# A change to a kernel

A Trainium2 kernel in raw Bass. Each change is traced through the code before it is run; then its result is given, and at the end why.

## The inputs

From the reference program:

~~~python
kernel_name = 'mk_macaron_d1_jaxref_r8_261d13'
~~~

The reference program's inputs, by name, type and shape:

~~~text
L0_attn_resid: float32 [4, 1024, 128]
L0_attn_W_Q: float32 [128, 16, 64]
L0_attn_W_K: float32 [128, 16, 64]
L0_attn_W_V: float32 [128, 16, 64]
L0_attn_W_out: float32 [64, 16, 128]
L0_attn_b_out: float32 [128]
L0_ffn_wqkv: float32 [2, 128, 1536]
L0_ffn_q_scale: float32 [2, 64]
L0_ffn_k_scale: float32 [2, 64]
L0_ffn_wo: float32 [2, 512, 128]
L0_ffn_ln_g: float32 [2, 128]
L0_ffn_ln_b: float32 [2, 128]
L0_ffn_w1: float32 [2, 128, 682]
L0_ffn_b1: float32 [2, 682]
L0_ffn_w2: float32 [2, 341, 128]
L0_ffn_b2: float32 [2, 128]
~~~

## The kernel

This version passes the check below. Parts that the changes do not touch are left out, as marked.

~~~python
from contextlib import ExitStack
import concourse.bass as bass
from concourse import mybir
F32 = mybir.dt.float32
BF16 = mybir.dt.bfloat16
F32R = mybir.dt.float32r
ACT = mybir.ActivationFunctionType
ALU = mybir.AluOpType
AX = mybir.AxisListType
P = 128
BANK = 512
GROUP = BANK // P
# ... lines 13 to 15 left out
def build_program(nc, x_in, wq_t, wk_t, wv, w_out, b_out, wqkv, qk_scale, wo, ln_g, ln_b,
                  w1, b1, w2, b2, rot_cos, rot_sin, local_mask, not_first, causal_mask, identity,
                  out):
    B, TOKENS, DIM = x_in.shape
    T = TOKENS // P
    DEPTH, _, INNER3 = wqkv.shape
    INNER = INNER3 // 3
    DH = qk_scale.shape[3]
    HEADS = INNER // DH
    PAIRS = HEADS // 2
    HID = w2.shape[1]
    HC = (HID + P - 1) // P
    HROWS = [min(P, HID - P * j) for j in range(HC)]
    NT = DEPTH * T
    W = P // 2
    AH = wq_t.shape[1]
    ADH = wq_t.shape[0]
    APAIRS = AH // 2
    CAUSAL_SCALE = float(ADH) ** -0.5
    assert DIM == P and DH == W and ADH == W and B * P == BANK and INNER == BANK
    with ExitStack() as ctx:
        def sb(name, shape, dt=F32, at=ctx):
            return at.enter_context(nc.sbuf_tensor(name, shape, dt))
# ... lines 39 to 41 left out
        ident = sb("ident", [P, P])
# ... lines 43 to 75 left out
        xn = sb("xn", [P, T, P])
        local = ExitStack()
        y = sb("y", [P, B, NT, P], at=local)
        h_hi = sb("h_hi", [P, 2, B, P + 4], F32R, at=local)
# ... lines 80 to 87 left out
        v_cur = sb("v_cur", [P, B, INNER], at=local)
# ... lines 89 to 104 left out
        xn_parts = sb("xn_parts", [P, 2, T * P], F32R, at=causal)
        m_sb = sb("m_sb", [P, 2, APAIRS, 2, P], F32R, at=causal)
        wv_hi = sb("wv_hi", [P, AH * ADH], F32R, at=causal)
        wv_lo = sb("wv_lo", [P, AH * ADH], F32R, at=causal)
# ... lines 109 to 125 left out
        ps_v = bank("ps_v")
        ps_t = bank("ps_t")
        ps_s = bank("ps_s", 2)
        ps_w = bank("ps_w")
# ... lines 130 to 137 left out
        names = """
            ln_stats ln_aggr ln_veps ln_rstd ln_out
            wqkv_hi wqkv_ready w1_hi w1_ready b1_folded b1_ready
            zeroed row_zeroed turned_in h_hi h_ready
            qk_made squared rot_cos rot_sin rotated summed clamped powered scaled
            q_turned k_turned q_ready k_ready s_made max_ready exp_done inverted
            p_lo_turned p_hi_turned pt_lo pt_hi v_made v_ready z_made z_normed z_turned z_ready
            o_made y1_ready
# ... lines 146 to 152 stand in the diff
        v_own = [sem(f"v_own{b}") for b in range(B)]
        v_prev = [sem(f"v_prev{b}") for b in range(B)]
        def wait(eng, s, n):
            if not isinstance(n, int) or n > 0:
                eng.wait_ge(s, n)
# ... lines 158 to 161 left out
        NU = NT * B
# ... lines 163 to 171 left out
        def unit(v):
            return 0 <= v < NU
        def tile(m):
            return 0 <= m < NT
        def pe_stack(pe, p):
            U, N = NU * p, NT * p
            def turn_in(i):
                if i < T:
                    pe.wait_ge(S["ln_out"], T * p + i + 1)
                else:
                    pe.wait_ge(S["y2_done"], N + i - T + 1)
                for b in range(B):
                    mm = pe.transpose(ps_w[:, P * b:P * b + P], y[:, b, i, :], ident[:])
                mm.then_inc(S["turned_in"], 1)
# ... lines 186 to 195 left out
            for s in range(-1, SLOTS):
                i, k = divmod(s, B)
                lay = min(i, NT - 1) // T
                def project(dst, c_, b):
                    cols = slice(INNER * c_, INNER * c_ + INNER)
                    for n, (part_h, part_w) in enumerate(PARTS):
                        mm = pe.matmul(dst, (h_hi, h_lo)[part_h][:, i % 2, b, 0:P],
                                       (wqkv_hi, wqkv_lo)[part_w][:, lay, cols],
                                       start=(n == 0), stop=(n == len(PARTS) - 1))
                    return mm
# ... lines 206 to 216 left out
                def project_v():
                    wait(pe, S["v_ready"], U + s)
                    project(ps_v[:, :], 2, k).then_inc(S["v_made"], 1)
# ... lines 220 to 239 left out
                def project_out(v):
                    pe.wait_ge(S["z_ready"], U + v + 1)
                    for j in range(PAIRS):
                        mm = pe.matmul(ps_z[:, 0:P], z_t[:, j, :], wo_sb[:, v // B // T, j, :],
                                       start=(j == 0), stop=(j == PAIRS - 1))
                    mm.then_inc(S["o_made"], 1)
# ... lines 246 to 278 left out
                def values(v):
                    m, b = v // B, v % B
                    wait(pe, S["y1_ready"], U + v)
                    pe.wait_ge(S["v_ready"], U + v + 1)
                    pe.wait_ge(v_own[b], 16 * (N + m + 1))
                    wait(pe, v_prev[b], 16 * ((NT - 1) * p + m))
                    pe.wait_ge(S["pt_lo"], U + v + 1)
                    pe.wait_ge(S["pt_hi"], U + v + 1)
                    for h in range(HEADS):
                        for w in range(2):
                            mm = pe.matmul(ps_z[W * w:W * w + W, DH * h:DH * h + DH],
                                           probs_t[:, slot(h), W * w:W * w + W],
                                           (v_mix, v_cur)[w][:, b, DH * h:DH * h + DH],
                                           start=True, stop=True, skip_group_check=True)
                    mm.then_inc(S["z_made"], 1)
                def turn_z(v):
                    pe.wait_ge(S["z_normed"], U + v + 1)
                    for j in range(PAIRS):
                        mm = pe.transpose(ps_z[:, P * j:P * j + P], z_n[:, 2 * j:2 * j + 2, :], ident[:])
                    mm.then_inc(S["z_turned"], 1)
                def narrow(m):
                    pe.wait_ge(S["u_done"], HC * (N + m) + HC)
                    for b in range(B):
                        for j in range(HC):
                            rows = HROWS[j] + (j == HC - 1)
                            mm = pe.matmul(ps_t[:, P * b:P * b + P], u_t[0:rows, j, P * b:P * b + P],
                                           w2_sb[0:rows, m // T, j, :], start=(j == 0), stop=(j == HC - 1))
                    mm.then_inc(S["w2_made"], 1)
                def turn_hidden(m):
                    pe.wait_ge(S["hn_ready"], N + m + 1)
                    for b in range(B):
                        mm = pe.transpose(ps_t[:, P * b:P * b + P], hn[:, b, :], ident[:])
                    mm.then_inc(S["hn_turned"], 1)
                def widen(m, j):
                    if j == 0:
                        pe.wait_ge(S["hn_ready_t"], N + m + 1)
                        if m % T == 0:
                            pe.wait_ge(S["w1_ready"], DEPTH)
                        if p == 0 and m == NT - 1:
                            pe.wait_ge(S["ca_z_ready"], 1)
# ... lines 319 to 323 left out
                    for c_, dst in enumerate(wide_banks(j)):
                        cols = slice(HID * c_ + P * j, HID * c_ + P * j + HROWS[j])
                        for n, (part_h, part_w) in enumerate(PARTS):
                            mm = pe.matmul(dst[0:HROWS[j], :], (w1_hi, w1_lo)[part_w][:, m // T, cols],
                                           (hn_hi, hn_lo)[part_h][:, :],
                                           start=(n == 0), stop=(n == len(PARTS) - 1))
                    mm.then_inc(S["gv_made"], 1)
                def turn_heads():
                    pe.wait_ge(wqk_loaded, 16 * 4)
# ... lines 333 to 339 stand in the diff
                if unit(s):
                    project_qk()
                turn_banks_free()
                if unit(s - 2):
# ... lines 344 to 377 left out
        def wide_banks(j):
            return ((ps_qk[:, 0:BANK], ps_qk[:, BANK:2 * BANK]), (ps_t, ps_w),
                    (ps_s[:, 0:BANK], ps_s[:, BANK:2 * BANK]))[j]
        def act_stack(act, p):
            U, N = NU * p, NT * p
            sc = nc.scalar
            def place_tile(i):
# ... lines 385 to 391 stand in the diff
                        e = sc.copy(part[W:P, par, :, 0], part[W:P, 1 - par, :, P])
                    else:
                        e = sc.activation(part[W:P, par, :, 0], src[W:P, :, 0], ACT.Copy, scale=0.0)
                e.then_inc(S["h_hi"], 1)
            def split_rest():
                act.wait_ge(const_loaded, CONSTS)
                for lay in range(1, DEPTH):
                    for c_ in range(3):
                        cols = slice(INNER * c_, INNER * c_ + INNER)
# ... lines 401 to 405 left out
            for s in range(-1, SLOTS):
                i, k = divmod(s, B)
                def square():
                    act.wait_ge(S["qk_made"], U + s + 1)
                    wait(act, S["summed"], U + s)
                    sc.activation(sq[:, :, :, :], ps_qk[:, :], ACT.Square).then_inc(S["squared"], 1)
# ... lines 412 to 417 left out
                def p_out(v):
                    act.wait_ge(S["p_lo_turned"], U + v + 1)
                    sc.copy(probs_t[:, 0:GROUP, :], ps_t[:, :]).then_inc(S["pt_lo"], 1)
                    act.wait_ge(S["p_hi_turned"], U + v + 1)
                    sc.copy(probs_t[:, GROUP:HEADS, :], ps_w[:, :]).then_inc(S["pt_hi"], 1)
                def exponentials(v, half):
                    if half == 0:
                        act.wait_ge(S["max_ready"], U + v + 1)
                        wait(act, S["inverted"], U + v - 1)
                    for h in range(GROUP * half, GROUP * half + GROUP):
                        e = sc.activation(probs[:, h, :], ps_s[:, P * h:P * h + P], ACT.Exp,
# ... lines 429 to 440 stand in the diff
                def gelu(m, j):
                    act.wait_ge(S["gv_made"], HC * (N + m) + j + 1)
                    if j == 0:
                        wait(act, S["w2_made"], N + m)
                    sc.activation(u_t[0:HROWS[j], j, :], wide_banks(j)[1][0:HROWS[j], :], ACT.Gelu,
                                  bias=b1_col[0:HROWS[j], m // T, 1, j:j + 1]).then_inc(S["gelu_done"], 1)
                def z_out(v):
                    act.wait_ge(S["z_turned"], U + v + 1)
                    sc.copy(z_t[:, :, :], ps_z[:, :].rearrange("p (j t) -> p j t", j=PAIRS))\
                      .then_inc(S["z_ready"], 1)
                def heads_out():
                    act.wait_ge(S["m_made"], AH - 3)
                    for g, done in enumerate(("m_hi", "m_hi", "ca_pt_act", "ca_exp")):
                        src = (ps_qk, ps_s)[g // 2][:, BANK * (g % 2):BANK * (g % 2) + BANK]
                        sc.copy(m_sb[:, g // 2, GROUP * (g % 2):GROUP * (g % 2) + GROUP, 0, :],
                                src.rearrange("p (h k) -> p h k", h=GROUP)).then_inc(S[done], 1)
# ... lines 457 to 466 stand in the diff
                    exponentials(s - 2, 0)
                if k == 1 and tile(i - 2):
                    hidden_out(i - 2)
                if k == 2 and tile(i + 1):
# ... lines 471 to 478 stand in the diff
                if wide:
                    sc.activation(warm[:, 0:1], eps_t[:, 0:1], ACT.Gelu)
                    gelu(i - 2, 0)
                    gelu(i - 2, 1)
                if unit(s - 3):
                    z_out(s - 3)
                if wide:
                    gelu(i - 2, 2)
                    sc.activation(warm[:, 1:2], eps_t[:, 0:1], ACT.Exp)
                if p == 0 and s == NU + 4:
                    heads_out()
# ... lines 490 to 497 stand in the diff
            v.tensor_copy(ident_bf[:, :], ident[:, :])
            v.tensor_copy(cmask[:, :, :], probs[:, 3:5, :])
            v.tensor_copy(half_ident[:, :, :], probs[:, 5:7, :])
            v.tensor_copy(lmask[:, :, :], probs[:, 0:3, :]).then_inc(masks_ready, 1)
            dve.wait_ge(masks_ready, 1)
        def scale_tables(dve, lay):
            v = nc.vector
            half, tiles = DH // 2, slice(lay * T, lay * T + T)
# ... lines 506 to 513 left out
        def split_wqkv(dve, lay):
            for c_ in range(3):
                cols = slice(INNER * c_, INNER * c_ + INNER)
                dve.wait_ge(S["wqkv_hi"], 3 * lay + c_ + 1)
                nc.vector.tensor_tensor(wqkv_lo[:, lay, cols], raw_wqkv(lay, c_),
                                        wqkv_hi[:, lay, cols], ALU.subtract).then_inc(S["wqkv_ready"], 1)
        def split_w1(dve):
# ... lines 521 to 526 left out
            for lay in range(DEPTH):
                dve.wait_ge(S["w1_hi"], lay + 1)
                v.scalar_tensor_tensor(w1_lo[:, lay, :], raw_w1(lay), g_col[:, lay:lay + 1],
                                       w1_hi[:, lay, :], ALU.mult, ALU.subtract).then_inc(S["w1_ready"], 1)
# ... lines 531 to 548 left out
        def pool_enter(pool, p, t):
# ... lines 550 to 558 left out
            for b in range(B):
                st = g.tensor_scalar(y[:, b, t, :], x[:, b, t, :], ln_mv[:, b, 0:1], ln_rs[:, b:b + 1],
                                     ALU.subtract, ALU.mult)
            st.then_inc(S["ln_out"], 1)
        def dve_stack(dve, p):
            v = nc.vector
            U, N = NU * p, NT * p
# ... lines 566 to 574 stand in the diff
                    dve.wait_ge(S["exp_done"], U + u + 1)
                    wait(dve, S["z_normed"], U + u)
                    v.reciprocal(rinv[:, :], rsum[:, u % 2, :]).then_inc(S["inverted"], 1)
                def q_out(u):
                    dve.wait_ge(S["q_turned"], U + u + 1)
                    v.tensor_copy(q_t[:, u % 2, :, :], ps_t[:, :].rearrange("p (j t) -> p j t", j=PAIRS))\
                     .then_inc(S["q_ready"], 1)
# ... lines 582 to 587 left out
                def rotate_sin():
                    wait(dve, S["rotated"], U + s)
                    half = DH // 2
                    src = ps_qk[:, :].rearrange("p (c h d) -> p c h d", c=2, h=HEADS)
# ... lines 592 to 609 left out
                def row_max(u):
                    dve.wait_ge(S["s_made"], U + u + 1)
                    wait(dve, S["exp_done"], U + u - 1)
                    v.tensor_reduce(nmax[:, u % 2, :], ps_s[:, :].rearrange("p (h c) -> p h c", h=HEADS),
                                    AX.X, ALU.max, negate=True).then_inc(S["max_ready"], 1)
# ... lines 615 to 622 left out
                def hidden_stats(m):
                    dve.wait_ge(S["h2_copied"], h2_count(p, m))
                    dve.wait_ge(S["row_zeroed"], DEPTH * p + m // T + 1)
                    wait(dve, S["hn_ready"], N + m)
                    for b in range(B):
                        st = v.bn_stats(stats[:, b, :], h2[:, b, :])
                    st.then_inc(S["c_stats"], 1)
                    dve.wait_ge(S["c_stats"], N + m + 1)
                    v.memset(spare[:, :], 0.0)
                    for b in range(B):
                        st = v.bn_aggr(mv[:, b, :], stats[:, b, :])
                    st.then_inc(S["c_agg"], 1)
# ... lines 635 to 651 left out
                def finish_tile(m):
                    t = into(m)
                    dve.wait_ge(S["y2_done"], N + m + 1)
# ... lines 655 to 665 left out
                def heads_rest():
                    for g, (ready, n, done) in enumerate((("m_hi", 1, "ca_x_added"), ("m_hi", 2, "ca_pt_dve"),
                                                          ("ca_pt_act", 1, "m_lo"), ("ca_exp", 1, "ca_z_ready"))):
                        dve.wait_ge(S[ready], n)
                        src = (ps_qk, ps_s)[g // 2][:, BANK * (g % 2):BANK * (g % 2) + BANK]
                        pairs = slice(GROUP * (g % 2), GROUP * (g % 2) + GROUP)
                        v.tensor_tensor(m_sb[:, g // 2, pairs, 1, :], src.rearrange("p (h k) -> p h k", h=GROUP),
                                        m_sb[:, g // 2, pairs, 0, :], ALU.subtract).then_inc(S[done], 1)
# ... lines 674 to 677 left out
                        scale_tables(dve, 0)
                    continue
                if unit(s - 3):
# ... lines 681 to 696 stand in the diff
                    hidden_rest(i - 2)
                if k == 2 and tile(i + 1):
                    place_rest(i + 1)
                if unit(s):
# ... lines 701 to 713 left out
                if p == 0 and s == NU + 5:
                    dve.wait_ge(S["wv_hi"], 1)
                    v.tensor_tensor(wv_lo[:, :], wv_raw, wv_hi[:, :], ALU.subtract).then_inc(S["wv_lo"], 1)
# ... lines 717 to 729 left out
        def pool_stack(pool, p):
            g = nc.gpsimd
            U, N = NU * p, NT * p
            for s in range(SLOTS):
# ... lines 734 to 783 left out
                if k == 2 and tile(i - 1) and (i - 1) % T == 0:
                    if p == 0:
                        pool.wait_ge(S["wqkv_ready"], 3 * DEPTH)
                    wait(pool, S["hn_ready"], N + i - 1)
                    pool.wait_ge(S["scaled"], U + s + 1)
                    g.memset(h2[0:1, :, W:P], 0.0).then_inc(S["row_zeroed"], 1)
                    pool.wait_ge(S["row_zeroed"], DEPTH * p + (i - 1) // T + 1)
        HALF = T // 2
        UNITS = 2 * T
# ... lines 793 to 800 left out
            return CAUSAL_SCALE if g < 2 else 1.0
        def start_bank(g):
            return (ps_s[:, 0:BANK], ps_s[:, BANK:2 * BANK], ps_v, ps_t, ps_w, ps_z,
# ... lines 804 to 827 stand in the diff
                    pe.wait_ge(S["ca_exp"], 1 + UNITS * n + 2 * (i - 1))
                elif tail:
                    pe.wait_ge(S["ca_exp"], 1 + UNITS * n)
# ... lines 831 to 840 left out
                for half in range(2):
                    for h in range(2):
                        r = slice(W * h, W * h + W)
                        mm = pe.matmul((ps_qk, ps_s)[h][:, at + P * i:at + P * i + P], half_ident[r, half, :],
                                       cmask[r, half, :], start=False, stop=(half == 1), skip_group_check=True)
                        if half:
                            mm.then_inc(S["ca_s"], 1)
            def turn(n, i, h):
                pe.wait_ge(S["ca_exp"], 1 + UNITS * n + 2 * i + h + 1)
                for g in range(groups(i)):
                    k = groups_before(i, h, g)
                    dst, read = ((ps_v, "ca_pt_dve"), (ps_t, "ca_pt_act"))[k % 2]
                    pe.wait_ge(S[read], 1 + EV * n + k // 2)
                    for kt in range(GROUP * g, min(i + 1, GROUP * g + GROUP)):
# ... lines 855 to 866 stand in the diff
                    for h in range(2):
                        mm = pe.matmul(ps_z[W * h:W * h + W, P * (i % HALF):P * (i % HALF) + P],
                                       va[:, pair // 2 % 2, kt, P * (pair % 2) + W * h:P * (pair % 2) + W * h + W], ca_pt[:, i % 2, h, kt, :],
                                       start=(kt == 0), stop=(kt == i), skip_group_check=True)
                mm.then_inc(S["ca_pv"], 1)
            def spread_inverses(n, half):
                pe.wait_ge(S["ca_rinv_ready"], 2 * n + half + 1)
                for i in range(HALF * half, HALF * half + HALF):
                    mm = pe.transpose(ps_w[:, P * (i % HALF):P * (i % HALF) + P],
                                      ca_rinv[:, i % HALF, :, :], ident[:])
                mm.then_inc(S["ca_r_made"], 1)
            def project_out(n, pair, half):
                pe.wait_ge(S["ca_z_ready"], 1 + 2 * n + half + 1)
                for i in range(HALF):
                    mm = pe.matmul(ps_w[:, P * i:P * i + P], ca_z[:, P * i:P * i + P],
                                   wout_sb[:, pair, :], start=True, stop=True)
                mm.then_inc(S["ca_o"], 1)
            def project(pair, g, dst=ps_w):
                for m, (part_m, part_x) in enumerate(PARTS):
                    mm = pe.matmul(dst[:, 0:BANK], m_sb[:, g // 2, pair, part_m, :],
                                   xn_parts[:, part_x, BANK * (g % 2):BANK * (g % 2) + BANK],
# ... lines 888 to 956 stand in the diff
                    pe.wait_ge(S["ca_x_added"], 1 + 2 * n)
                spread_inverses(n, 0)
# ... lines 959 to 993 stand in the diff
            def evacuate(n, i, h):
                for g in range(groups(i)):
                    k = groups_before(i, h, g)
                    if k % 2:
                        act.wait_ge(S["ca_pt"], 2 * EV * n + k + 1)
# ... lines 999 to 1031 stand in the diff
                exponential(n, par, 2, 1)
                if tail:
                    spread_out(n - 1, 1)
                evacuate(n, 1, 0)
                evacuate(n, 1, 1)
                exponential(n, par, 3, 0)
                exponential(n, par, 3, 1)
# ... lines 1039 to 1058 stand in the diff
            def q_rest(n, par, g, src=ps_w):
                dve.wait_ge(S["ca_q_hi"], 4 * n + g + 1)
                cols = slice(BANK * (g % 2), BANK * (g % 2) + BANK)
                v.scalar_tensor_tensor(qm[:, par, g // 2, 1, cols], src[:, 0:BANK], part_scale(g),
                                       qm[:, par, g // 2, 0, cols], ALU.mult, ALU.subtract)\
                 .then_inc(S["ca_q_ready"], 1)
            def evacuate(n, i, h):
                for g in range(groups(i)):
                    k = groups_before(i, h, g)
                    if k % 2 == 0:
                        dve.wait_ge(S["ca_pt"], 2 * EV * n + k + 1)
# ... lines 1070 to 1077 stand in the diff
                dve.wait_ge(S["ca_exp"], 1 + UNITS * n + UNITS // 2 * (half + 1))
                wait(dve, S["ca_r_made"], 1 + 2 * n + half)
                v.reciprocal(ca_inv[:, :, :], ca_rsum[:, par, HALF * half:HALF * half + HALF, :])\
                 .then_inc(S["ca_inverted"], 1)
                dve.wait_ge(S["ca_inverted"], 2 * n + half + 1)
                v.tensor_copy(ca_rinv[:, :, :, :], ca_inv[:, :, :].unsqueeze(3).broadcast_to([P, HALF, 2, W]))\
                 .then_inc(S["ca_rinv_ready"], 1)
            def z_out(n, half):
# ... lines 1086 to 1119 stand in the diff
                evacuate(n, 0, 0)
                evacuate(n, 0, 1)
                if tail:
                    z_out(n - 1, 1)
                row_max(n, par, 3, 0)
                row_max(n, par, 3, 1)
# ... lines 1126 to 1132 stand in the diff
                    q_rest(n + 1, 1 - par, 0)
                row_max(n, par, 4, 0)
                row_max(n, par, 4, 1)
                evacuate(n, 3, 0)
                evacuate(n, 3, 1)
                invert(n, par, 0)
# ... lines 1139 to 1146 stand in the diff
                    q_rest(n + 1, 1 - par, 2)
# ... lines 1148 to 1177 stand in the diff
                    st.then_inc(S["ca_xn"], 1)
                pool.wait_ge(S["ca_xn"], b + 1)
                g.tensor_tensor(x[:, b, :, :], x[:, b, :, :], bout_row[:, :].unsqueeze(1).broadcast_to([P, T, P]),
# ... lines 1181 to 1183 left out
        def load_rest(sp):
# ... lines 1185 to 1192 left out
            for dst, src in masks:
                sp.dma_start(dst, src).then_inc(mask_loaded, 16)
# ... lines 1195 to 1204 left out
            for dst, src in rest:
                sp.dma_start(dst, src).then_inc(const_loaded, 16)
        def sp_stack(sp, p):
            U, N = NU * p, NT * p
# ... lines 1209 to 1341 left out
    pair = lambda a, b: np.concatenate([a, b], axis=1)
# ... lines 1343 to 1346 left out
    own, before = np.where(j <= i, 0.0, MASKED), np.where(j >= i, 0.0, MASKED)
# ... lines 1348 to 1385 left out
~~~

## The check

Each version is built for the chip and then run in the instruction-level simulator with its race detector on. The run must end, and the outputs must be finite and agree with the reference within bounds. A version can fail by a data race, a semaphore race, a deadlock, NaN or inf, wrong values, a read of memory that it has not written, or a refusal by the build. The simulator fills memory that was never written with NaN and refuses most reads of bytes that still belong to an earlier tile. The race detector takes semaphore waits and drains, with what follows from them, as order. Queue order serves between TensorE's matmuls and transposes, except in the row-tile case below; on another engine it does not order a compute instruction's write after an earlier compute instruction's read, whatever the distance. It also counts as data races, when nothing orders them, two engines on one PSUM bank and 32-partition quadrant, reads included; two matmuls from different row tiles of one tiling mode into one bank and quadrant; and two Pool instructions in which different Q7 cores both read or both write the same 16 partitions, the cores being counted from each operand's start partition. A wait on an engine's compute instruction covers its earlier compute instructions. Most reads of SBUF or PSUM bytes last written under another tensor's name are refused, padding included.

## Change 1, to the kernel above

~~~diff
--- before.py
+++ after.py
@@ -146,7 +146,7 @@
             h2_copied c_stats c_agg c_eps c_rstd hn_ready hn_turned hn_hi hn_ready_t
             gv_made gelu_done u_done w2_made y2_done
             m_made m_hi m_lo wv_hi wv_lo ca_stats ca_aggr ca_veps ca_rstd ca_xn ca_bias
-            ca_turned ca_xn_hi ca_xn_lo ca_proj ca_q_hi ca_q_ready ca_v_ready
+            ca_turned ca_xn_hi ca_xn_lo ca_proj ca_v_made ca_q_hi ca_q_ready ca_v_ready
             ca_s ca_max ca_exp ca_pt ca_pt_dve ca_pt_act ca_pv
             ca_inverted ca_rinv_ready ca_r_made ca_rt_ready ca_z_ready ca_o ca_x_added""".split()
         S = {n: sem(n) for n in names}
@@ -333,7 +333,7 @@
                     for c_ in range(2):
                         for j in range(APAIRS):
                             pe.transpose((ps_qk, ps_s)[c_][:, P * j:P * j + P], wqk_sb[:, c_, j, :], ident[:])\
-                              .then_inc(S[{0: "ca_r_made", 1: "ca_turned", 2: "ca_proj"}.get(APAIRS * c_ + j, "m_made")], 1)
+                              .then_inc(S[{0: "ca_r_made", 1: "ca_turned", 2: "ca_v_made"}.get(APAIRS * c_ + j, "m_made")], 1)
                 if s < 0:
                     turn_in(0)
                     continue
@@ -385,7 +385,7 @@
                 act.wait_ge(S["turned_in"], N + i + 1)
                 wait(act, S["h_ready"], N + i)
                 par, src = i % 2, ps_w[:, :].rearrange("p (b t) -> p b t", b=B)
-                sc.copy(h_hi[0:W, par, :, 0:P], src[0:W])
+                sc.copy(h_hi[0:W, par, :, 0:P], src[0:W]).then_inc(S["h_hi"], 1)
                 sc.copy(h_hi[W:P, par, :, 1:P + 1], src[W:P])
                 for part in (h_lo, h_hi):
                     if i % T:
@@ -429,12 +429,12 @@
                                           bias=nmax[:, v % 2, h:h + 1], accum_out=rsum[:, v % 2, h:h + 1])
                     if half:
                         e.then_inc(S["exp_done"], 1)
-                def v_out():
-                    act.wait_ge(S["v_made"], U + s + 1)
-                    if s >= B:
-                        act.wait_ge(S["z_made"], U + s - B + 1)
-                        act.wait_ge(v_prev[k], 16 * ((NT - 1) * p + i))
-                    sc.copy(v_cur[:, k, :], ps_v[:, :]).then_inc(S["v_ready"], 1)
+                def v_out(u):
+                    act.wait_ge(S["v_made"], U + u + 1)
+                    if u >= B:
+                        act.wait_ge(S["z_made"], U + u - B + 1)
+                        act.wait_ge(v_prev[u % B], 16 * ((NT - 1) * p + u // B))
+                    sc.copy(v_cur[:, u % B, :], ps_v[:, :]).then_inc(S["v_ready"], 1)
                 def hidden_out(m):
                     act.wait_ge(S["hn_turned"], N + m + 1)
                     sc.copy(hn_hi[:, :], ps_t[:, :]).then_inc(S["hn_hi"], 1)
@@ -457,10 +457,15 @@
                 if s < 0:
                     place_tile(0)
                     continue
-                if unit(s):
+                late = k in (0, 3)
+                if unit(s) and not late:
                     square()
                 if unit(s - 2):
                     k_out(s - 2)
+                if unit(s) and late:
+                    square()
+                if unit(s - 1):
+                    v_out(s - 1)
                 if unit(s - 3):
                     p_out(s - 3)
                 if unit(s - 2):
@@ -471,8 +476,6 @@
                     place_tile(i + 1)
                 if unit(s - 2):
                     exponentials(s - 2, 1)
-                if unit(s) and k == 0:
-                    v_out()
                 if p == 0 and s == 3:
                     split_rest()
                 wide = k == 3 and tile(i - 2)
@@ -490,8 +493,6 @@
                 if p == 0 and s == NU + 5:
                     act.wait_ge(wv_loaded, 16)
                     sc.copy(wv_hi[:, :], wv_raw).then_inc(S["wv_hi"], 1)
-                if unit(s) and k:
-                    v_out()
         def make_masks(dve):
             v = nc.vector
             dve.wait_ge(mask_loaded, MASKS)
@@ -566,9 +567,10 @@
             for s in range(-1, SLOTS):
                 i, k = divmod(s, B)
                 def place_rest(m):
-                    dve.wait_ge(S["h_hi"], N + m + 1)
                     par, src = m % 2, ps_w[:, :].rearrange("p (b t) -> p b t", b=B)
+                    dve.wait_ge(S["h_hi"], 2 * (N + m) + 1)
                     v.tensor_tensor(h_lo[0:W, par, :, 0:P], src[0:W], h_hi[0:W, par, :, 0:P], ALU.subtract)
+                    dve.wait_ge(S["h_hi"], 2 * (N + m) + 2)
                     v.tensor_tensor(h_lo[W:P, par, :, 1:P + 1], src[W:P], h_hi[W:P, par, :, 1:P + 1],
                                     ALU.subtract).then_inc(S["h_ready"], 1)
                 def invert(u):
@@ -681,16 +683,16 @@
                     invert(s - 3)
                 if unit(s - 2):
                     q_out(s - 2)
+                if k == 0 and tile(i - 2):
+                    hidden_stats(i - 2)
                 if unit(s):
                     rotate_cos()
                 if unit(s - 4):
                     add_attention(s - 4)
-                if k == 0 and tile(i - 2):
-                    hidden_stats(i - 2)
+                if unit(s - 2):
+                    row_max(s - 2)
                 if unit(s):
                     rotate_sin()
-                if unit(s - 2):
-                    row_max(s - 2)
                 if unit(s - 3):
                     norm_z(s - 3)
                 if k == 1 and tile(i - 2):
@@ -804,24 +806,29 @@
                     ps_qk[:, 0:BANK], ps_qk[:, BANK:2 * BANK])[g]
         EV = groups_before(T) // 2
         def causal(eng, start, pair_body, flush):
-            with eng.Fori(0, B) as b:
-                start(b, APAIRS * b)
-                for pair in range(APAIRS):
-                    pair_body(b, pair, APAIRS * b + pair, pair % 2, pair < APAIRS - 1, pair > 0)
-                flush(b, APAIRS * b + APAIRS)
-        def projected(n, pair, g):
-            return 1 + 6 * n + (2 if pair else 0) + g + 1
-        def v_groups(pair):
-            return 2 if pair < APAIRS - 2 else 0
-        def v_evacuated(n, pair):
-            return 2 * n + (4 if pair < APAIRS - 1 else 2)
+            start()
+            for n in range(LAST + 1):
+                pair_body(n, n % APAIRS, n % 2)
+            flush(LAST)
+        LAST = APAIRS * B - 1
+        def v_later(n):
+            couple = n // 2 + 1
+            if n % APAIRS < APAIRS - 2:
+                return couple, 2 * (n % 2)
+            return (couple, 0) if n % APAIRS == APAIRS - 1 and n < LAST else None
+        def v_finish(n):
+            return n // 2 if n and n % APAIRS == 0 else None
+        def enters(n):
+            return n // APAIRS + 1 if n % APAIRS == APAIRS - 2 and n < LAST - 1 else None
+        def v_asked(n):
+            return sum(2 for m in range(n) if v_later(m)) + 4 + sum(2 for m in range(n + 1) if v_finish(m) is not None)
         def pe_causal(pe):
             pe.wait_ge(S["y2_done"], NT)
             def scores(n, par, i, tail):
                 if i == 0:
                     pe.wait_ge(S["ca_q_ready"], 4 * n + 4)
                     if not tail:
-                        pe.wait_ge(S["ca_v_ready"], 2 * n + 4)
+                        pe.wait_ge(S["ca_v_ready"], 4)
                 if i >= HALF:
                     pe.wait_ge(S["ca_exp"], 1 + UNITS * n + 2 * i)
                 elif i >= 2:
@@ -855,12 +862,13 @@
                         mm = pe.transpose(dst[:, P * (kt % GROUP):P * (kt % GROUP) + P],
                                           ca_p[:, i % 2, h, P * kt:P * kt + P], ident[:])
                     mm.then_inc(S["ca_pt"], 1)
-            def values(n, pair, i):
+            def values(n, i):
+                pair = n % APAIRS
                 k = groups_before(i + 1)
                 pe.wait_ge(S["ca_pt_dve"], 1 + EV * n + (k + 1) // 2)
                 pe.wait_ge(S["ca_pt_act"], 1 + EV * n + k // 2)
                 if i == 0:
-                    pe.wait_ge(S["ca_v_ready"], 2 * n + (2 if pair % 2 else 4))
+                    pe.wait_ge(S["ca_v_ready"], 4 * (n // 2) + 4)
                 if i % HALF == 0:
                     pe.wait_ge(S["ca_z_ready"], 1 + 2 * n + i // HALF)
                 for kt in range(i + 1):
@@ -888,69 +896,86 @@
                                    start=(m == 0), stop=(m == len(PARTS) - 1))
                 mm.then_inc(S["ca_proj"], 1)
             def project_v(couple, g, dst=ps_w):
+                pairs = couple % (APAIRS // 2)
                 for kt in range(2 * g, 2 * g + 2):
                     for m, (part_x, part_w) in enumerate(PARTS):
                         mm = pe.matmul(dst[:, 2 * P * (kt % 2):2 * P * (kt % 2) + 2 * P],
                                        xn_parts[:, part_x, P * kt:P * kt + P],
-                                       (wv_hi, wv_lo)[part_w][:, 2 * P * couple:2 * P * couple + 2 * P],
+                                       (wv_hi, wv_lo)[part_w][:, 2 * P * pairs:2 * P * pairs + 2 * P],
                                        start=(m == 0), stop=(m == len(PARTS) - 1))
                 mm.then_inc(S["ca_proj"], 1)
-            def start(b, n):
-                pe.wait_ge(S["ca_exp"], 1 + UNITS * n)
-                pe.wait_ge(S["ca_z_ready"], 1 + 2 * n)
+            def turn_next(b, c):
                 pe.wait_ge(S["ca_xn"], b + 1)
+                for t in range(GROUP * c, GROUP * c + GROUP):
+                    mm = pe.transpose(ps_w[:, P * (t % GROUP):P * (t % GROUP) + P], xn[:, t, :], ident[:])
+                mm.then_inc(S["ca_turned"], 1)
+            def start():
+                pe.wait_ge(S["ca_exp"], 1)
+                pe.wait_ge(S["ca_z_ready"], 1)
+                pe.wait_ge(S["ca_xn"], 1)
                 for t in range(T):
                     mm = pe.transpose(ps_qk[:, P * t:P * t + P], xn[:, t, :], ident[:])
                 mm.then_inc(S["ca_turned"], 1)
-                pe.wait_ge(S["ca_xn_lo"], b + 1)
-                pe.wait_ge(S["ca_pt_dve"], 1 + EV * n)
-                pe.wait_ge(S["ca_pt_act"], 1 + EV * n)
+                pe.wait_ge(S["ca_xn_lo"], 1)
+                pe.wait_ge(S["ca_pt_dve"], 1)
+                pe.wait_ge(S["ca_pt_act"], 1)
                 for g in range(4):
                     project(0, g, start_bank(g))
-                pe.wait_ge(S["ca_x_added"], 1 + 2 * n)
+                pe.wait_ge(S["ca_x_added"], 1)
                 pe.wait_ge(S["wv_lo"], 1)
                 pe.wait_ge(heads_loaded, 16)
                 for g in range(4):
                     project_v(0, g, start_bank(4 + g))
-            def pair_body(b, pair, n, par, ahead, tail):
+            def pair_body(n, pair, par):
+                ahead, tail = n < LAST, n > 0
+                nxt = (pair + 1) % APAIRS
+                later, finish, enter = v_later(n), v_finish(n), enters(n)
                 scores(n, par, 0, tail)
                 scores(n, par, 1, tail)
+                if finish is not None:
+                    pe.wait_ge(S["ca_v_ready"], 4 * finish + 2)
+                    project_v(finish, 2)
                 if tail:
                     turn(n - 1, T - 1, 0)
+                    values(n - 1, T - 2)
                     turn(n - 1, T - 1, 1)
-                    values(n - 1, pair - 1, T - 2)
+                if finish is not None:
+                    pe.wait_ge(S["ca_v_ready"], 4 * finish + 3)
+                    project_v(finish, 3)
                 scores(n, par, 2, tail)
                 turn(n, 0, 0)
                 turn(n, 0, 1)
                 if tail:
-                    values(n - 1, pair - 1, T - 1)
-                    pe.wait_ge(S["ca_v_ready"], v_evacuated(n, pair))
+                    values(n - 1, T - 1)
+                    pe.wait_ge(S["ca_v_ready"], v_asked(n))
+                    if enters(n - 1):
+                        pe.wait_ge(S["ca_xn_lo"], 1 + 2 * enters(n - 1))
                     spread_inverses(n - 1, 1)
                 scores(n, par, 3, tail)
                 turn(n, 1, 0)
                 turn(n, 1, 1)
-                values(n, pair, 0)
+                values(n, 0)
                 if tail:
-                    project_out(n - 1, pair - 1, 1)
+                    project_out(n - 1, (pair - 1) % APAIRS, 1)
                 turn(n, 2, 0)
                 turn(n, 2, 1)
-                values(n, pair, 1)
+                values(n, 1)
                 if ahead:
                     if tail:
                         pe.wait_ge(S["ca_x_added"], 1 + 2 * n)
                     else:
-                        pe.wait_ge(S["ca_v_ready"], 2 * n + 4)
-                    project(pair + 1, 0)
+                        pe.wait_ge(S["ca_v_ready"], 4)
+                    project(nxt, 0)
                 scores(n, par, 4, tail)
                 turn(n, 3, 0)
                 turn(n, 3, 1)
-                values(n, pair, 2)
+                values(n, 2)
                 if ahead:
                     pe.wait_ge(S["ca_q_ready"], 4 * n + 5)
-                    project(pair + 1, 1)
+                    project(nxt, 1)
                 scores(n, par, 5, tail)
                 turn(n, 4, 0)
-                values(n, pair, 3)
+                values(n, 3)
                 if ahead:
                     pe.wait_ge(S["ca_q_ready"], 4 * n + 6)
                 else:
@@ -959,35 +984,41 @@
                 turn(n, 4, 1)
                 if ahead:
                     pe.wait_ge(S["ca_rt_ready"], 2 * n + 1)
-                    project(pair + 1, 2)
+                    project(nxt, 2)
                 scores(n, par, 6, tail)
                 turn(n, 5, 0)
-                values(n, pair, 4)
                 if ahead:
                     pe.wait_ge(S["ca_q_ready"], 4 * n + 7)
                 project_out(n, pair, 0)
+                values(n, 4)
                 turn(n, 5, 1)
                 if ahead:
                     pe.wait_ge(S["ca_x_added"], 1 + 2 * n + 1)
-                    project(pair + 1, 3)
+                    project(nxt, 3)
                 scores(n, par, 7, tail)
                 turn(n, 6, 0)
-                values(n, pair, 5)
-                if v_groups(pair):
+                values(n, 5)
+                if later:
                     pe.wait_ge(S["ca_q_ready"], 4 * n + 8)
-                    project_v(pair // 2 + 1, 2 * (pair % 2))
+                    project_v(later[0], later[1])
+                if enter:
+                    pe.wait_ge(S["ca_q_ready"], 4 * n + 8)
+                    turn_next(enter, 0)
                 turn(n, 6, 1)
-                if v_groups(pair):
-                    pe.wait_ge(S["ca_v_ready"], 2 * n + 5)
-                    project_v(pair // 2 + 1, 2 * (pair % 2) + 1)
-            def flush(b, n):
-                for h in range(2):
-                    turn(n - 1, T - 1, h)
-                values(n - 1, APAIRS - 1, T - 2)
-                values(n - 1, APAIRS - 1, T - 1)
-                pe.wait_ge(S["ca_x_added"], 1 + 2 * n - 1)
-                spread_inverses(n - 1, 1)
-                project_out(n - 1, APAIRS - 1, 1)
+                if later:
+                    pe.wait_ge(S["ca_v_ready"], 4 * later[0] + later[1] + 1)
+                    project_v(later[0], later[1] + 1)
+                if enter:
+                    pe.wait_ge(S["ca_xn_lo"], 2 * enter)
+                    turn_next(enter, 1)
+            def flush(n):
+                turn(n, T - 1, 0)
+                values(n, T - 2)
+                turn(n, T - 1, 1)
+                values(n, T - 1)
+                pe.wait_ge(S["ca_x_added"], 1 + 2 * n + 1)
+                spread_inverses(n, 1)
+                project_out(n, APAIRS - 1, 1)
             causal(pe, start, pair_body, flush)
         def act_causal(act):
             sc = nc.scalar
@@ -999,33 +1030,37 @@
                         k1 = min(i + 1, GROUP * g + GROUP)
                         sc.copy(ca_pt[:, i % 2, h, GROUP * g:k1, :], ps_t[:, 0:P * (k1 - GROUP * g)])\
                           .then_inc(S["ca_pt_act"], 1)
-            def q_out(n, pair, par, g, src=ps_w):
-                act.wait_ge(S["ca_proj"], projected(n, pair, g))
+            def q_out(n, par, g, src=ps_w):
+                act.wait_ge(S["ca_proj"], 1 + 4 * n + g + 1)
                 sc.activation(qm[:, par, g // 2, 0, BANK * (g % 2):BANK * (g % 2) + BANK], src[:, 0:BANK],
                               ACT.Copy, scale=part_scale(g)).then_inc(S["ca_q_hi"], 1)
             def spread_out(n, half):
                 act.wait_ge(S["ca_r_made"], 1 + 2 * n + half + 1)
                 sc.copy(ca_rt[:, :], ps_w[:, :]).then_inc(S["ca_rt_ready"], 1)
-            def start(b, n):
-                act.wait_ge(S["ca_turned"], 1 + b + 1)
+            def start():
+                act.wait_ge(S["ca_turned"], 2)
                 sc.copy(xn_parts[:, 0, :], ps_qk[:, :]).then_inc(S["ca_xn_hi"], 1)
                 for g in range(4):
-                    q_out(n, 0, 0, g, start_bank(g))
+                    q_out(0, 0, g, start_bank(g))
+            def enter_out(b, c):
+                act.wait_ge(S["ca_turned"], 2 * b + c + 1)
+                sc.copy(xn_parts[:, 0, BANK * c:BANK * c + BANK], ps_w[:, :]).then_inc(S["ca_xn_hi"], 1)
             def exponential(n, par, i, h):
                 act.wait_ge(S["ca_max"], UNITS * n + 2 * i + h + 1)
                 at, keys = score_bank(i), (i + 1) * P
                 sc.activation(ca_p[:, i % 2, h, 0:keys], (ps_qk, ps_s)[h][:, at:at + keys], ACT.Exp,
                               bias=ca_nmax[:, par, i, h:h + 1],
                               accum_out=ca_rsum[:, par, i, h:h + 1]).then_inc(S["ca_exp"], 1)
-            def pair_body(b, pair, n, par, ahead, tail):
+            def pair_body(n, pair, par):
+                ahead, tail, enter = n < LAST, n > 0, enters(n)
                 exponential(n, par, 0, 0)
                 if tail:
                     evacuate(n - 1, T - 1, 0)
                 exponential(n, par, 0, 1)
+                exponential(n, par, 1, 0)
+                exponential(n, par, 1, 1)
                 if tail:
                     evacuate(n - 1, T - 1, 1)
-                exponential(n, par, 1, 0)
-                exponential(n, par, 1, 1)
                 evacuate(n, 0, 0)
                 evacuate(n, 0, 1)
                 exponential(n, par, 2, 0)
@@ -1039,20 +1074,24 @@
                 evacuate(n, 2, 0)
                 evacuate(n, 2, 1)
                 if ahead:
-                    q_out(n + 1, pair + 1, 1 - par, 0)
+                    q_out(n + 1, 1 - par, 0)
                 for i in range(HALF, T):
                     evacuate(n, i - 1, 0)
                     exponential(n, par, i, 0)
-                    exponential(n, par, i, 1)
                     if i == 5:
                         spread_out(n, 0)
+                    if i == 7 and enter:
+                        enter_out(enter, 0)
+                    exponential(n, par, i, 1)
                     evacuate(n, i - 1, 1)
                     if ahead and i < 7:
-                        q_out(n + 1, pair + 1, 1 - par, i - 3)
-            def flush(b, n):
+                        q_out(n + 1, 1 - par, i - 3)
+                if enter:
+                    enter_out(enter, 1)
+            def flush(n):
                 for h in range(2):
-                    evacuate(n - 1, T - 1, h)
-                spread_out(n - 1, 1)
+                    evacuate(n, T - 1, h)
+                spread_out(n, 1)
             causal(act, start, pair_body, flush)
         def dve_causal(dve):
             v = nc.vector
@@ -1070,8 +1109,8 @@
                         k1 = min(i + 1, GROUP * g + GROUP)
                         v.tensor_copy(ca_pt[:, i % 2, h, GROUP * g:k1, :], ps_v[:, 0:P * (k1 - GROUP * g)])\
                          .then_inc(S["ca_pt_dve"], 1)
-            def v_out(n, pair, couple, g, at, src=ps_w):
-                dve.wait_ge(S["ca_proj"], projected(n, pair, 4 + at))
+            def v_out(couple, g, src=ps_w):
+                dve.wait_ge(S["ca_v_made"], 4 * couple + g + 1)
                 v.tensor_copy(va[:, couple % 2, 2 * g:2 * g + 2, :], src[:, 0:BANK])\
                  .then_inc(S["ca_v_ready"], 1)
             def invert(n, par, half):
@@ -1086,34 +1125,47 @@
                 dve.wait_ge(S["ca_rt_ready"], 2 * n + half + 1)
                 dve.wait_ge(S["ca_pv"], T * n + HALF * (half + 1))
                 v.tensor_tensor(ca_z[:, :], ps_z[:, :], ca_rt[:, :], ALU.mult).then_inc(S["ca_z_ready"], 1)
-            def x_add(b, n, half):
+            def x_add(n, half):
+                b = n // APAIRS
                 dve.wait_ge(S["ca_o"], 2 * n + half + 1)
                 dve.wait_ge(S["ca_bias"], b + 1)
                 dve.wait_ge(S["ca_x_added"], 1 + 2 * n + half)
-                tiles = x[:, bass.ds(b, 1), HALF * half:HALF * half + HALF, :]
+                tiles = x[:, b:b + 1, HALF * half:HALF * half + HALF, :]
                 v.tensor_tensor(tiles, tiles, ps_w[:, :], ALU.add).then_inc(S["ca_x_added"], 1)
-            def start(b, n):
-                dve.wait_ge(S["ca_xn_hi"], b + 1)
+            def start():
+                dve.wait_ge(S["ca_xn_hi"], 1)
                 v.tensor_tensor(xn_parts[:, 1, :], ps_qk[:, :], xn_parts[:, 0, :], ALU.subtract)\
                  .then_inc(S["ca_xn_lo"], 1)
                 for g in range(4):
-                    q_rest(n, 0, g, start_bank(g))
+                    q_rest(0, 0, g, start_bank(g))
                 for g in range(4):
-                    v_out(n, 0, 0, g, g, start_bank(4 + g))
+                    v_out(0, g, start_bank(4 + g))
+            def enter_rest(b, c):
+                dve.wait_ge(S["ca_xn_hi"], 2 * b + c)
+                cols = slice(BANK * c, BANK * c + BANK)
+                v.tensor_tensor(xn_parts[:, 1, cols], ps_w[:, :], xn_parts[:, 0, cols], ALU.subtract)\
+                 .then_inc(S["ca_xn_lo"], 1)
             def row_max(n, par, i, h):
                 dve.wait_ge(S["ca_s"], UNITS * n + 2 * i + h + 1)
                 at, keys = score_bank(i), (i + 1) * P
                 v.tensor_reduce(ca_nmax[:, par, i, h:h + 1], (ps_qk, ps_s)[h][:, at:at + keys],
                                 AX.X, ALU.max, negate=True).then_inc(S["ca_max"], 1)
-            def pair_body(b, pair, n, par, ahead, tail):
+            def pair_body(n, pair, par):
+                ahead, tail = n < LAST, n > 0
+                later, finish, enter = v_later(n), v_finish(n), enters(n)
                 row_max(n, par, 0, 0)
                 row_max(n, par, 0, 1)
+                if finish is not None:
+                    v_out(finish, 2)
                 if tail:
                     evacuate(n - 1, T - 1, 0)
                 row_max(n, par, 1, 0)
                 row_max(n, par, 1, 1)
                 if tail:
                     evacuate(n - 1, T - 1, 1)
+                if finish is not None:
+                    v_out(finish, 3)
+                if tail:
                     invert(n - 1, 1 - par, 1)
                 row_max(n, par, 2, 0)
                 row_max(n, par, 2, 1)
@@ -1126,7 +1178,7 @@
                 evacuate(n, 1, 0)
                 evacuate(n, 1, 1)
                 if tail:
-                    x_add(b, n - 1, 1)
+                    x_add(n - 1, 1)
                 evacuate(n, 2, 0)
                 evacuate(n, 2, 1)
                 if ahead:
@@ -1139,8 +1191,8 @@
                 if ahead:
                     q_rest(n + 1, 1 - par, 1)
                 row_max(n, par, 5, 0)
+                evacuate(n, 4, 0)
                 row_max(n, par, 5, 1)
-                evacuate(n, 4, 0)
                 z_out(n, 0)
                 evacuate(n, 4, 1)
                 if ahead:
@@ -1148,30 +1200,34 @@
                 row_max(n, par, 6, 0)
                 row_max(n, par, 6, 1)
                 evacuate(n, 5, 0)
-                x_add(b, n, 0)
+                x_add(n, 0)
                 evacuate(n, 5, 1)
                 if ahead:
                     q_rest(n + 1, 1 - par, 3)
                 row_max(n, par, 7, 0)
                 row_max(n, par, 7, 1)
                 evacuate(n, 6, 0)
-                if v_groups(pair):
-                    v_out(n + 1, pair + 1, pair // 2 + 1, 2 * (pair % 2), 0)
+                if later:
+                    v_out(later[0], later[1])
+                if enter:
+                    enter_rest(enter, 0)
                 evacuate(n, 6, 1)
-                if v_groups(pair):
-                    v_out(n + 1, pair + 1, pair // 2 + 1, 2 * (pair % 2) + 1, 1)
-            def flush(b, n):
+                if later:
+                    v_out(later[0], later[1] + 1)
+                if enter:
+                    enter_rest(enter, 1)
+            def flush(n):
                 for h in range(2):
-                    evacuate(n - 1, T - 1, h)
-                invert(n - 1, 1, 1)
-                z_out(n - 1, 1)
-                x_add(b, n - 1, 1)
+                    evacuate(n, T - 1, h)
+                invert(n, 1, 1)
+                z_out(n, 1)
+                x_add(n, 1)
             causal(dve, start, pair_body, flush)
         def pool_causal(pool):
             g = nc.gpsimd
             for b in range(B):
                 if b:
-                    pool.wait_ge(S["ca_turned"], 1 + b)
+                    pool.wait_ge(S["ca_turned"], 2 * b)
                     for t in range(T):
                         st = g.tensor_scalar(xn[:, t, :], x[:, b, t, :], ca_mv[:, b, t, 0:1],
                                              ca_rstd[:, b, t:t + 1], ALU.subtract, ALU.mult)
~~~

### Trace

1. Hunks in order.
   - Names: adds `ca_v_made`.
   - `turn_heads`: index 2 now increments `ca_v_made` instead of `ca_proj`.
   - `place_tile`: the first copy increments `h_hi`.
   - ACT `v_out(u)`: takes a unit. It is called as `v_out(s - 1)` after `k_out` and `square`; the two old calls go. `square` moves behind `k_out` for k 0 and 3.
   - `place_rest`: two waits on `h_hi`.
   - DVE slot: `hidden_stats` and `row_max` move earlier.
   - `causal`: the Fori becomes an unrolled loop over n = 0..LAST. New helpers `v_later`, `v_finish`, `enters`, `v_asked`; `projected` goes.
   - PE causal: new waits on `ca_v_ready`, `project_v` with `pairs`, `turn_next` into `ps_w`, one `start()`, reordered `values`.
   - ACT causal: `q_out` waits `1 + 4 * n + g + 1` on `ca_proj`; `enter_out`; moved exponentials and evacuations.
   - DVE causal: `v_out(couple, g)` waits on `ca_v_made`; `enter_rest`; `x_add` indexes x statically; moved evacuations.
   - Pool: waits `2 * b` on `ca_turned`.

2. `place_tile` and `place_rest`. For m = 0, p = 0, DVE waits `h_hi` >= 1, then reads `src[0:W]` and `h_hi[0:W]`. ACT's first copy wrote exactly `h_hi[0:W, par, :, 0:P]`. Can the early DVE read of `ps_w` meet ACT's copy of `src[W:P]`? They use partitions 0-63 and 64-127, different quadrants of the bank, and the Trainium skill's page on PSUM lets different quadrants be accessed together. The DVE write to `h_lo[0:W]` and ACT's write to `part[W:P, par, :, 0]` are also disjoint in partitions. The second half waits for 2, which the last `e.then_inc(S["h_hi"], 1)` supplies. For m = 1 the values are 3 and 4, two increments per tile, so the counts agree. Other waiters on `h_hi`, if any, are in left-out lines.

3. ACT `v_out(s - 1)`. At s = 1 it waits `v_made` >= 1, from `project_v` in slot 0. PE in slot 1 waits `v_ready` >= 1 before it projects again; ACT supplies that in slot 1 after `square` and `k_out(-1)`, the latter skipped. At s = 5, u = 4: `z_made` >= 1 and `v_prev[0]` >= 16, which belong to unit 0 and tile 1's predecessor. The last unit, u = NU - 1, is handled at s = NU if `SLOTS` reaches past it; `heads_out` at s = NU + 4 shows that it does. The buffer index `u % B` equals the old k of that unit. PE's order inside a slot is left out, so the interplay of `k_out` with `project_v` cannot be fully traced; no printed line contradicts it.

4. DVE moves. `row_max(s - 2)` waits `s_made`, which the printed lines tie to PE scores in `ps_s`; `rotate_sin` reads `ps_qk`. `hidden_stats(i - 2)` at k = 0 concerns units up to 4(i-2)+3 = s - 5, whose `add_attention` ran a slot earlier on DVE. Nothing printed blocks either.

5. `turn_heads`. There are APAIRS * 2 = AH transposes. Index 0 goes to `ca_r_made`, 1 to `ca_turned`, 2 to `ca_v_made`, and the remaining AH - 3 to `m_made`, matching `act.wait_ge(S["m_made"], AH - 3)`. So `ca_v_made` becomes 1 and `ca_proj` stays 0 on entry to the causal part. Does the rest agree with these bases? `q_out` waits `1 + 4 * n + g + 1`, a base of 1 on `ca_proj`; `v_out` waits `4 * couple + g + 1`, a base of 0 on `ca_v_made`. Both disagree with what `turn_heads` leaves behind, so the increments must be listed.

6. Increments of `ca_proj`: `project` ends with `mm.then_inc(S["ca_proj"], 1)`. `project_v` has an added `pairs` line and a changed slice, but its last line is an unchanged context line, `mm.then_inc(S["ca_proj"], 1)`. Increments of `ca_v_made`: only the one in `turn_heads`. The name is new in this change, and a left-out line is unchanged from a version in which `S` had no such key, so no left-out line can increment it. Its final value is 1.

7. Running `start()`. PE transposes into `ps_qk`, and `ca_turned` becomes 2. ACT copies, DVE subtracts, `ca_xn_lo` becomes 1. PE runs `project(0, g)` for g = 0..3: `ca_proj` = 1, 2, 3, 4. ACT `q_out` waits for 2, 3, 4, 5. The first three pass, each one projection later than needed. The fourth needs 5. PE meanwhile waits `ca_x_added` >= 1, `wv_lo` and `heads_loaded`, none of which depends on `q_out`, then issues `project_v(0, 0..3)`: `ca_proj` = 5, 6, 7, 8. So ACT finishes all four and does not stall here.

8. DVE then runs `q_rest` for g = 0..3 and reaches `v_out(0, 0, ps_w)`, waiting `ca_v_made` >= 1. That was met long ago by `turn_heads`. Is the read of `ps_w` then unordered with the matmuls of `project_v(0, 0)`? DVE's `q_rest` for g = 3 waited `ca_q_hi` >= 4, whose ACT producer waited `ca_proj` >= 5, which is the completion of `project_v(0, 0)`. By that accident the read is ordered, so no data race occurs here. `ca_v_ready` becomes 1.

9. Next on DVE is `v_out(0, 1, ps_z)`: `dve.wait_ge(S["ca_v_made"], 2)`. The value is 1 and nothing remaining raises it. DVE stops for good.

10. PE enters `pair_body(0, 0, 0)`; `scores(0, 0, 0, False)` waits `ca_q_ready` >= 4, which is met, then `ca_v_ready` >= 4, with the value at 1. PE stops. ACT waits in `exponential(0, 0, 0, 0)` for `ca_max` >= 1, which DVE would give after `start()`. Pool at b = 1 passes `ca_turned` >= 2, but nothing it does feeds `ca_v_made`. All compute engines end blocked.

11. Remaining places, briefly. `enter_out(1, 0)` would wait `ca_turned` >= 3, matching start's 2 plus one; `enter_rest(1, 0)` would wait `ca_xn_hi` >= 2, also matching. `pairs = couple % (APAIRS // 2)` keeps the `wv` slice in range. `q_out(1, 0)` would wait `ca_proj` >= 6 although it already stands at 8, so it could read `ps_w` before its projection; that instruction lies beyond the stall and never executes. No new operand puts Pool on PSUM.

12. Weighing: the stall in step 9 holds on every schedule, because a wait for 2 faces a semaphore with a single increment. The early release of `q_out` is never reached, and the opening-stage moves show no race in printed lines. The forecast is a hang at DVE's second `v_out` of `start()`.

Verdict before the run: it deadlocks (chance of passing: 2 in 100).

### Result

The version deadlocked.

~~~text
DeadlockException: Deadlock detected!
simulate(): machine quiescent with 76 timeline(s) still parked — deadlock:
  core 0 I-27256: parked on SemWait { wait: SyncWait { sync_type: semaphore, id: 193, ant_name: Some("ca_max"), wait_mode: sem_ge_imm, wait_value: Some(1), wait_reg: None }, receive_overhead_ns: 8 }
  core 0 I-33579: parked on SemWait { wait: SyncWait { sync_type: semaphore, id: 188, ant_name: Some("ca_v_made"), wait_mode: sem_ge_imm, wait_value: Some(2), wait_reg: None }, receive_overhead_ns: 7 }
[cut]
~~~

## Trying a fix

Steps 5, 6 and 9 found it: wait value 2 on `ca_v_made`; the `ca_max` line is step 10's ACT; the rest is cut. `project_v` must increment `ca_v_made`, `turn_heads` `ca_proj`. Separately, `exponential(n, par, 1, 1)` overwrites `ca_p[:, 1, 1]` before `turn(n - 1, T - 1, 1)`; `evacuate` must precede it.

~~~diff
--- before.py
+++ after.py
@@ -334,5 +334,5 @@
                         for j in range(APAIRS):
                             pe.transpose((ps_qk, ps_s)[c_][:, P * j:P * j + P], wqk_sb[:, c_, j, :], ident[:])\
-                              .then_inc(S[{0: "ca_r_made", 1: "ca_turned", 2: "ca_v_made"}.get(APAIRS * c_ + j, "m_made")], 1)
+                              .then_inc(S[{0: "ca_r_made", 1: "ca_turned", 2: "ca_proj"}.get(APAIRS * c_ + j, "m_made")], 1)
                 if s < 0:
                     turn_in(0)
@@ -904,5 +904,5 @@
                                        (wv_hi, wv_lo)[part_w][:, 2 * P * pairs:2 * P * pairs + 2 * P],
                                        start=(m == 0), stop=(m == len(PARTS) - 1))
-                mm.then_inc(S["ca_proj"], 1)
+                mm.then_inc(S["ca_v_made"], 1)
             def turn_next(b, c):
                 pe.wait_ge(S["ca_xn"], b + 1)
@@ -1059,7 +1059,7 @@
                 exponential(n, par, 0, 1)
                 exponential(n, par, 1, 0)
-                exponential(n, par, 1, 1)
                 if tail:
                     evacuate(n - 1, T - 1, 1)
+                exponential(n, par, 1, 1)
                 evacuate(n, 0, 0)
                 evacuate(n, 0, 1)
~~~

`ca_proj` then starts at 1 and gains four per pair, and `ca_v_made` starts at 0 and gains four per couple, as `q_out` and `v_out` count. The moved `evacuate` waits for the transposes of the old probabilities before `ca_p` is overwritten. PE reaches those transposes without `exponential(n, par, 1, 1)`, so no cycle appears. The remaining risk is a fault in the opening stages, whose lines are partly left out. Chance of passing: 76 in 100.

The patched version passed the check.

The run confirms that the three hunks together pass; none was tested alone and nothing ran on a chip, so hunk 3 rests on the code. That ACT's `evacuate(n - 1, T - 1, 1)` waits for both groups of the transposes rests also on `groups` and `groups_before`, whose lines are left out: it waits only where `k` is odd. The patch cures the fault and keeps the split semaphores. It gives up only the part of the move that put `exponential(n, par, 1, 1)` ahead of the evacuation. `turn_heads` could instead have stayed, with the base in `q_out` lowered to 0 and that in `v_out` raised to 1.

## Why change 1 failed

The deciding rule comes from the code and the message: a wait needs increments that add up to the value it names. Before the change `project` and `project_v` shared one semaphore, and `projected` counted both on top of the one increment from `turn_heads`. A chip would hang as well; the Trainium skill's page on debugging hangs lists unsatisfiable semaphore waits as a cause.

The second fault, read from the code, has its own rule: a write needs order after the last read of its bytes. Before the change ACT ran `evacuate(n - 1, T - 1, 1)`, with its wait on `ca_pt`, ahead of both exponentials of tile 1.

The trace in hindsight. The forecast was right, by the right cause. Steps 6 and 9 decided it and hold. Steps 2, 3 and 4 rested partly on left-out lines; the patched version got past those stages and passed.

The early release of `q_out(1, 0)` in step 11 is gone in the patched version: there `ca_proj` is 1 + 4 = 5 after `start()`, and only the projection for `q_out(1, 0)` brings it to 6.

The trace missed a further fault beyond the stall, among the moves that step 1 only lists. The `ca_max` wait of `exponential(n, par, 1, 1)` leads back to `scores(n, par, 1, tail)`, and the evacuations of `T - 1, 0` that come earlier on ACT and DVE lead back to `turn(n - 1, T - 1, 0)`. PE issues both before `turn(n - 1, T - 1, 1)`, the reader of the bytes it overwrites. Hunk 3 puts the evacuation first again; no run reached the failing order.

The accidental ordering of step 8 becomes a direct one, since `ca_v_made` then reaches 1 by `project_v(0, 0)` itself.

To carry over. When a change splits one semaphore into two, list every increment of both, the one-off initial ones included, and compare each waiter's base and count with that list. An unchanged context line at the end of a producer can be the missed edit. When it also moves a write ahead of a wait, find which wait covered the last read of the overwritten bytes.
